# A change to a kernel

A Trainium2 kernel in raw Bass. Each change is traced through the code before it is run; then its result is given, and at the end why.

## The inputs

From the reference program:

~~~python
kernel_name = 'mk_adj_seq_d2_adj_r2_1bf499'
~~~

The reference program's inputs, by name, type and shape:

~~~text
x: float32 [32, 256, 256]
adj: int32 [32, 256, 256]
L0_gnn_Wq: float32 [256, 256]
L0_gnn_Wk: float32 [256, 256]
L0_gnn_Wv: float32 [256, 256]
L0_gnn_Wo: float32 [256, 256]
L0_gnn_bo: float32 [256]
L0_gnn_gamma: float32 [256]
L0_gnn_beta: float32 [256]
L1_gnn_Wq: float32 [256, 256]
L1_gnn_Wk: float32 [256, 256]
L1_gnn_Wv: float32 [256, 256]
L1_gnn_Wo: float32 [256, 256]
L1_gnn_bo: float32 [256]
L1_gnn_gamma: float32 [256]
L1_gnn_beta: float32 [256]
~~~

## The kernel

This version passes the check below.

~~~python
from contextlib import ExitStack
import concourse.bass as bass
from concourse import mybir
F32 = mybir.dt.float32
F32R = mybir.dt.float32r
BF16 = mybir.dt.bfloat16
I32 = mybir.dt.int32
ALU = mybir.AluOpType
ACT = mybir.ActivationFunctionType
P = 128
EPS = 1e-5
MASKED = 2.0 ** 127
LAYERS = 2
FACTORS = ("WqT", "WkT", "WvT", "Wo")
WARM_UP = 5
DMA = 16
class Item:
    def __init__(self, layer, n, b, n2, n4, b4, round, mask):
        self.layer, self.n, self.b = layer, n, b
        self.n2, self.n4, self.b4, self.round = n2, n4, b4, round
        self.mask = mask
def item_order(graphs):
    order = [(0, b) for b in range(5)] + [(1, 0), (1, 1)]
    for b in range(5, graphs - 1):
        order += [(0, b), (1, b - 3)]
    return order[:-1] + [(0, graphs - 1)] + [(1, b) for b in range(graphs - 5, graphs)]
def gnn_two_layers(nc, x, x_t, adj, weights, out):
    B, L, D = x.shape
    LC, DC = L // P, D // P
    assert (LC, DC) == (2, 2)
    ORDER = item_order(B)
    ITEMS = len(ORDER)
    POS = {pair: k for k, pair in enumerate(ORDER)}
    FIRST, BODY = 9, 8
    TURNS = (ITEMS - FIRST - 9) // BODY
    assert all(ORDER[k + BODY * t] == (ORDER[k][0], ORDER[k][1] + BODY // 2 * t)
               for k in range(FIRST - 2, FIRST + BODY + 2) for t in range(TURNS))
    SPARE, SPARE_MASK = (0, B - 5), 4
    DRAIN = 2
    SCALE = -1.0 / float(D) ** 0.5
    ROOT_D = float(D) ** 0.5
    def item(k, turn):
        if not 0 <= k < ITEMS:
            return None
        layer, b = ORDER[k]
        return Item(layer, n=turn * BODY + k, b=turn * (BODY // 2) + b, n2=k % 2, n4=k % 4, b4=b % 4,
                    round=turn + b // 4, mask=SPARE_MASK if b in SPARE and isinstance(turn, int) else b % 4)
    def wait_items(eng, sem, it, lag=0):
        if isinstance(it.n, int) and it.n - lag + 1 <= 0:
            return
        eng.wait_ge(sem, it.n + (1 - lag))
    def run_slots(eng, slot):
        for k in range(FIRST):
            slot(k, 0)
        with eng.Fori(0, TURNS) as turn:
            for k in range(FIRST, FIRST + BODY):
                slot(k, turn)
        for k in range(FIRST + BODY * TURNS, ITEMS + DRAIN):
            slot(k, 0)
    with ExitStack() as ctx:
        def sb(name, shape, dt=F32):
            return ctx.enter_context(nc.sbuf_tensor(name, shape, dt))
        def bank(name):
            return ctx.enter_context(nc.psum_tensor(name, [P, 2, 256], F32))
        def sem(name):
            return ctx.enter_context(nc.semaphore(name))
        ident = sb("ident", [P, P])
        minus_half = sb("minus_half", [P, LC])
        d_eps = sb("d_eps", [P, LC])
        a_hi = [sb(f"a_hi{l}", [P, DC, D], F32R) for l in range(LAYERS)]
        a_lo = [sb(f"a_lo{l}", [P, DC, D], F32R) for l in range(LAYERS)]
        hc_hi = [[sb(f"hc_hi{l}{i}", [P, DC, 2, L], F32R) for i in range(2)] for l in range(LAYERS)]
        hc_lo = [[sb(f"hc_lo{l}{i}", [P, DC, 2, L], F32R) for i in range(2)] for l in range(LAYERS)]
        bo = [sb(f"bo{l}", [P, D]) for l in range(LAYERS)]
        gamma = [sb(f"gamma{l}", [P, D]) for l in range(LAYERS)]
        beta = [sb(f"beta{l}", [P, D]) for l in range(LAYERS)]
        w_in = {(l, w): sb(f"w_{w}{l}", [P, DC, D]) for l in range(LAYERS) for w in FACTORS}
        xt_in = [sb(f"xt_in{i}", [P, DC, L]) for i in range(4)]
        x_in = [sb(f"x_in{i}", [P, LC, D]) for i in range(4)]
        adj_in = [sb(f"adj_in{i}", [P, LC, L], I32) for i in range(4)]
        mask = [sb(f"mask{i}", [P, LC, L], BF16) for i in range(5)]
        x_mid = [sb(f"x_mid{i}", [P, LC, D]) for i in range(4)]
        x_out = sb("x_out", [P, LC, D])
        xt_hi = [sb(f"xt_hi{i}", [P, DC, L], F32R) for i in range(4)]
        xt_lo = [sb(f"xt_lo{i}", [P, DC, L], F32R) for i in range(4)]
        v_hi = [sb(f"v_hi{i}", [P, LC, D], F32R) for i in range(2)]
        v_lo = [sb(f"v_lo{i}", [P, LC, D], F32R) for i in range(2)]
        prob = sb("prob", [P, LC, L])
        pt_hi = sb("pt_hi", [P, LC, L], F32R)
        pt_lo = sb("pt_lo", [P, LC, L], F32R)
        x_bias = [sb(f"x_bias{i}", [P, LC, D]) for i in range(2)]
        y = [sb(f"y{i}", [P, LC, D]) for i in range(2)]
        centred = [sb(f"centred{i}", [P, LC, D]) for i in range(2)]
        normal = [sb(f"normal{i}", [P, LC, D]) for i in range(2)]
        square = [sb(f"square{i}", [P, LC, D]) for i in range(2)]
        neg_max = [sb(f"neg_max{i}", [P, LC]) for i in range(2)]
        row_sum = [sb(f"row_sum{i}", [P, LC]) for i in range(2)]
        row_inv = [sb(f"row_inv{i}", [P, LC]) for i in range(2)]
        y_sum = [sb(f"y_sum{i}", [P, LC]) for i in range(2)]
        neg_mean = [sb(f"neg_mean{i}", [P, LC]) for i in range(2)]
        square_sum = [sb(f"square_sum{i}", [P, LC]) for i in range(2)]
        var_eps = [sb(f"var_eps{i}", [P, LC]) for i in range(2)]
        rstd = [sb(f"rstd{i}", [P, LC]) for i in range(2)]
        ps_xt, ps_h, ps_pt, ps_o, ps_w0, ps_w1 = (
            bank(n) for n in ("ps_xt", "ps_h", "ps_pt", "ps_o", "ps_w0", "ps_w1"))
        ps_sv = ctx.enter_context(nc.psum_tensor("ps_sv", [P, LC, 2, L], F32))
        ps_v = ps_sv[:, :, 1, :]
        ps_w = [ps_w0, ps_w1]
        qk_loaded = [sem(f"qk_loaded{l}") for l in range(LAYERS)]
        vo_loaded = [sem(f"vo_loaded{l}") for l in range(LAYERS)]
        vec_loaded = [sem(f"vec_loaded{l}") for l in range(LAYERS)]
        xt_loaded = [sem(f"xt_loaded{i}") for i in range(4)]
        x_loaded = [sem(f"x_loaded{i}") for i in range(4)]
        adj_loaded = [sem(f"adj_loaded{i}") for i in range(4)]
        stored = sem("stored")
        ident_zero, ident_done, consts_done, gamma_done = (
            sem(n) for n in ("ident_zero", "ident_done", "consts_done", "gamma_done"))
        w_psum, w_hi_done, w_lo_done, c_copied = (
            sem(n) for n in ("w_psum", "w_hi_done", "w_lo_done", "c_copied"))
        h_psum, pt_psum, o_psum = (sem(n) for n in ("h_psum", "pt_psum", "o_psum"))
        sv_psum = [sem(f"sv_psum{c}") for c in range(LC)]
        s_masked = [sem(f"s_masked{c}") for c in range(LC)]
        xt_hi_done, h_hi_done, v_hi_done, pt_hi_done = (
            sem(n) for n in ("xt_hi_done", "h_hi_done", "v_hi_done", "pt_hi_done"))
        xt_lo_done, h_lo_done, v_lo_done, pt_lo_done = (
            sem(n) for n in ("xt_lo_done", "h_lo_done", "v_lo_done", "pt_lo_done"))
        prob_done, inv_done, y_done, mean_done, square_done = (
            sem(n) for n in ("prob_done", "inv_done", "y_done", "mean_done", "square_done"))
        x_bias_done, centred_done, var_done, rstd_done, normal_done = (
            sem(n) for n in ("x_bias_done", "centred_done", "var_done", "rstd_done", "normal_done"))
        mask_done, xt_psum, mid_done, out_done = (sem(n) for n in ("mask_done", "xt_psum", "mid_done", "out_done"))
        last_done = sem("last_done")
        x_rows = x.rearrange("b (c p) d -> b p c d", p=P)
        xt_rows = x_t.rearrange("b (c p) l -> b p c l", p=P)
        adj_rows = adj.rearrange("b (c p) m -> b p c m", p=P)
        out_rows = out.rearrange("b (c p) d -> b p c d", p=P)
        block = ctx.enter_context(nc.Block())
        @block.sync
        def _(sp):
            def load(dst, src, loaded):
                sp.dma_start(dst[:], src).then_inc(loaded, DMA)
            def load_weight(l, w, loaded):
                load(w_in[l, w], weights[l, w].rearrange("(c p) n -> p c n", p=P), loaded[l])
            load_weight(0, "WqT", qk_loaded)
            load_weight(0, "WkT", qk_loaded)
            load(xt_in[0], xt_rows[0], xt_loaded[0])
            load_weight(0, "WvT", vo_loaded)
            load_weight(0, "Wo", vo_loaded)
            load(xt_in[1], xt_rows[1], xt_loaded[1])
            load(adj_in[0], adj_rows[0], adj_loaded[0])
            load(adj_in[1], adj_rows[1], adj_loaded[1])
            load(x_in[0], x_rows[0], x_loaded[0])
            for l in range(LAYERS):
                for tile, name in ((bo, "bo"), (gamma, "gamma"), (beta, "beta")):
                    load(tile[l], weights[l, name].partition_broadcast(P), vec_loaded[l])
                if l == 0:
                    for w in FACTORS:
                        load_weight(1, w, qk_loaded if w in ("WqT", "WkT") else vo_loaded)
                    load(x_in[1], x_rows[1], x_loaded[1])
                    for b in range(2, 4):
                        load(xt_in[b], xt_rows[b], xt_loaded[b])
                        load(adj_in[b], adj_rows[b], adj_loaded[b])
                        load(x_in[b], x_rows[b], x_loaded[b])
            def slot(k, turn):
                old = item(k - 2, turn)
                if old is not None and old.layer == 0 and ORDER[k - 2][1] + 4 < B:
                    wait_items(sp, xt_lo_done, old)
                    load(xt_in[old.b4], xt_rows[old.b + 4], xt_loaded[old.b4])
                    wait_items(sp, x_bias_done, old)
                    load(x_in[old.b4], x_rows[old.b + 4], x_loaded[old.b4])
                    sp.wait_ge(mask_done, old.b + 1)
                    load(adj_in[old.b4], adj_rows[old.b + 4], adj_loaded[old.b4])
                if old is not None and old.layer == 1 and k - 2 < ITEMS - 1:
                    sp.wait_ge(out_done, old.b + 1)
                    sp.dma_start(out_rows[old.b], x_out[:]).then_inc(stored, DMA)
            run_slots(sp, slot)
            sp.wait_ge(stored, DMA * (B - 1))
            for c in range(LC):
                sp.wait_ge(last_done, c + 1)
                sp.dma_start(out_rows[B - 1][:, c, :], x_out[:, c, :]).then_inc(stored, DMA)
            sp.wait_ge(stored, DMA * (B - 1 + LC))
        @block.tensor
        def _(pe):
            def transpose4(dst, src):
                for f in range(2):
                    for r in range(2):
                        last = nc.tensor.transpose(dst[:, f, r * P:(r + 1) * P], src[:, r, f * P:(f + 1) * P],
                                                   ident[:])
                return last
            def product(dst, lhs_hi, lhs_lo, rhs_hi, rhs_lo):
                for r in range(2):
                    rows = slice(r * P, (r + 1) * P)
                    terms = [(h, g, f) for f in range(2)
                             for h, g in ((lhs_lo, rhs_hi), (lhs_hi, rhs_lo), (lhs_hi, rhs_hi))]
                    for i, (h, g, f) in enumerate(terms):
                        last = nc.tensor.matmul(dst[:, r, :], h[:, f, rows], g[:, f, :],
                                                start=(i == 0), stop=(i == len(terms) - 1))
                return last
            def combine_weights(l, i):
                lhs, rhs, loaded = ("WkT", "WqT", qk_loaded) if i == 0 else ("WvT", "Wo", vo_loaded)
                pe.wait_ge(loaded[l], 2 * DMA)
                if l > 0:
                    pe.wait_ge(w_lo_done, 2 * (l - 1) + i + 1)
                for r in range(2):
                    for f in range(2):
                        last = nc.tensor.matmul(ps_w[i][:, r, :], w_in[l, lhs][:, f, r * P:(r + 1) * P],
                                                w_in[l, rhs][:, f, :], start=(f == 0), stop=(f == 1))
                last.then_inc(w_psum, 1)
            pe.wait_ge(ident_done, 1)
            for i in range(WARM_UP):
                nc.tensor.matmul(ps_xt[:, 0, 0:P], ident[:], ident[:], start=True, stop=True)
            combine_weights(0, 0)
            combine_weights(0, 1)
            def project(it, k):
                if k == 0 or k == POS[1, 0]:
                    pe.wait_ge(w_lo_done, 1 if k == 0 else 2 * LAYERS)
                wait_items(pe, xt_lo_done, it)
                wait_items(pe, h_lo_done, it, lag=1)
                product(ps_h, a_hi[it.layer], a_lo[it.layer], xt_hi[it.n4], xt_lo[it.n4]).then_inc(h_psum, 1)
            def scores_and_values(it, k):
                if k == 0:
                    pe.wait_ge(w_lo_done, 2)
                elif k == 1 or k == POS[1, 0]:
                    pe.wait_ge(c_copied, 2 if k == 1 else 2 * LAYERS)
                wait_items(pe, h_lo_done, it)
                wait_items(pe, v_lo_done, it, lag=1)
                xh, xl, hh, hl = xt_hi[it.n4], xt_lo[it.n4], hc_hi[it.layer][it.n2], hc_lo[it.layer][it.n2]
                for c in range(LC):
                    rows = slice(c * P, (c + 1) * P)
                    terms = [(u, w, f) for f in range(DC) for u, w in ((xl, hh), (xh, hl), (xh, hh))]
                    for i, (u, w, f) in enumerate(terms):
                        last = nc.tensor.matmul(ps_sv[:, c, :, :], u[:, f, rows], w[:, f, :, :],
                                                start=(i == 0), stop=(i == len(terms) - 1))
                    last.then_inc(sv_psum[c], 1)
            def slot(k, turn):
                it, before, after, later = (item(k + d, turn) for d in (0, -1, 1, 2))
                if after is not None:
                    project(after, k + 1)
                if k in (1, 2):
                    combine_weights(1, k - 1)
                if before is not None:
                    wait_items(pe, prob_done, before)
                    transpose4(ps_pt, prob).then_inc(pt_psum, 1)
                if later is not None and later.layer == 1:
                    pe.wait_ge(mid_done, later.b + 1)
                    transpose4(ps_xt, x_mid[later.b4]).then_inc(xt_psum, 1)
                if it is not None:
                    scores_and_values(it, k)
                if before is not None:
                    wait_items(pe, pt_lo_done, before)
                    wait_items(pe, v_lo_done, before)
                    wait_items(pe, y_done, before, lag=1)
                    product(ps_o, pt_hi, pt_lo, v_hi[before.n2], v_lo[before.n2]).then_inc(o_psum, 1)
            project(item(0, 0), 0)
            run_slots(pe, slot)
        @block.scalar
        def _(act):
            def split_weights(l):
                act.wait_ge(w_psum, 2 * l + 1)
                nc.scalar.activation(a_hi[l][:], ps_w[0][:], ACT.Copy, scale=SCALE).then_inc(w_hi_done, 1)
                act.wait_ge(w_psum, 2 * l + 2)
                nc.scalar.activation(hc_hi[l][0][:, :, 1, :], ps_w[1][:], ACT.Copy).then_inc(w_hi_done, 1)
            def high_half(it, psum_ready, dst, src, done):
                wait_items(act, psum_ready, it)
                nc.scalar.activation(dst, src, ACT.Copy).then_inc(done, 1)
            def high_half_of_x(it):
                wait_items(act, sv_psum[1], it, lag=4)
                if it.layer == 1:
                    act.wait_ge(xt_psum, it.b + 1)
                    src = ps_xt
                else:
                    act.wait_ge(xt_loaded[it.b4], it.round * DMA + DMA)
                    src = xt_in[it.b4]
                nc.scalar.activation(xt_hi[it.n4][:], src[:], ACT.Copy).then_inc(xt_hi_done, 1)
            def high_half_of_h(it):
                high_half(it, h_psum, hc_hi[it.layer][it.n2][:, :, 0, :], ps_h[:], h_hi_done)
            def slot(k, turn):
                it, before, after, later, old = (item(k + d, turn) for d in (0, -1, 1, 2, -2))
                if later is not None and later.layer == 0:
                    high_half_of_x(later)
                if after is not None:
                    high_half_of_h(after)
                if before is not None:
                    high_half(before, pt_psum, pt_hi[:], ps_pt[:], pt_hi_done)
                if old is not None:
                    wait_items(act, mean_done, old)
                    for c in range(LC):
                        last = nc.scalar.activation(square[old.n2][:, c, :], y[old.n2][:, c, :], ACT.Square,
                                                    bias=neg_mean[old.n2][:, c:c + 1],
                                                    accum_out=square_sum[old.n2][:, c:c + 1])
                    last.then_inc(square_done, 1)
                if later is not None and later.layer == 1:
                    high_half_of_x(later)
                if k == 2:
                    split_weights(1)
                if it is not None:
                    for c in range(LC):
                        wait_items(act, s_masked[c], it)
                        last = nc.scalar.activation(prob[:, c, :], ps_sv[:, c, 0, :], ACT.Exp, scale=-1.0,
                                                    bias=neg_max[it.n2][:, c:c + 1],
                                                    accum_out=row_sum[it.n2][:, c:c + 1])
                    last.then_inc(prob_done, 1)
                    high_half(it, sv_psum[1], v_hi[it.n2][:], ps_v, v_hi_done)
            high_half_of_x(item(0, 0))
            high_half_of_x(item(1, 0))
            split_weights(0)
            high_half_of_h(item(0, 0))
            run_slots(act, slot)
        @block.vector
        def _(dve):
            nc.vector.memset(minus_half[:], -0.5).then_inc(consts_done, 1)
            nc.vector.memset(d_eps[:], D * EPS).then_inc(consts_done, 1)
            def split_weights(l):
                for i, (hi, lo, scale) in enumerate(((a_hi[l][:], a_lo[l][:], SCALE),
                                                     (hc_hi[l][0][:, :, 1, :], hc_lo[l][0][:, :, 1, :], 1.0))):
                    dve.wait_ge(w_hi_done, 2 * l + i + 1)
                    nc.vector.scalar_tensor_tensor(lo, ps_w[i][:], scale, hi.bitcast(F32),
                                                   ALU.mult, ALU.subtract).then_inc(w_lo_done, 1)
            def low_half(it, hi_done, dst, src, hi, done):
                wait_items(dve, hi_done, it)
                nc.vector.tensor_tensor(dst, src, hi.bitcast(F32), ALU.subtract).then_inc(done, 1)
            def low_half_of_h(it):
                low_half(it, h_hi_done, hc_lo[it.layer][it.n2][:, :, 0, :], ps_h[:],
                         hc_hi[it.layer][it.n2][:, :, 0, :], h_lo_done)
            def mask_scores(it, before, c):
                if it is not None:
                    wait_items(dve, sv_psum[c], it)
                    dve.wait_ge(mask_done, it.b + 1)
                if before is not None:
                    last = nc.vector.reciprocal(row_inv[before.n2][:, c:c + 1], row_sum[before.n2][:, c:c + 1])
                    if c == LC - 1:
                        last.then_inc(inv_done, 1)
                if it is not None:
                    nc.vector.tensor_tensor_reduce(out=ps_sv[:, c, 0, :], in0=ps_sv[:, c, 0, :],
                                                   in1=mask[it.mask][:, c, :], scale=1.0, scalar=3.0e38,
                                                   op0=ALU.add, op1=ALU.min,
                                                   accum_out=neg_max[it.n2][:, c:c + 1]).then_inc(s_masked[c], 1)
            def slot(k, turn):
                it, before, after, later, old = (item(k + d, turn) for d in (0, -1, 1, 2, -2))
                if old is not None:
                    wait_items(dve, square_done, old, lag=2)
                    wait_items(dve, inv_done, old)
                    wait_items(dve, o_psum, old)
                    wait_items(dve, x_bias_done, old)
                    for c in range(LC):
                        last = nc.vector.scalar_tensor_tensor(y[old.n2][:, c, :], ps_o[:, c, :],
                                                              row_inv[old.n2][:, c:c + 1], x_bias[old.n2][:, c, :],
                                                              ALU.mult, ALU.add, accum_out=y_sum[old.n2][:, c:c + 1])
                    last.then_inc(y_done, 1)
                    wait_items(dve, y_done, old)
                    nc.vector.tensor_scalar(neg_mean[old.n2][:], y_sum[old.n2][:], -1.0 / D, None,
                                            ALU.mult).then_inc(mean_done, 1)
                if after is not None:
                    low_half_of_h(after)
                if before is not None:
                    low_half(before, pt_hi_done, pt_lo[:], ps_pt[:], pt_hi[:], pt_lo_done)
                mask_scores(it, before, 0)
                if later is not None and later.layer == 1:
                    low_half(later, xt_hi_done, xt_lo[later.n4][:], ps_xt[:], xt_hi[later.n4][:], xt_lo_done)
                mask_scores(it, before, 1)
                if old is not None:
                    wait_items(dve, normal_done, old, lag=2)
                    if k - 2 in (0, POS[1, 0]):
                        dve.wait_ge(gamma_done, ORDER[k - 2][0] + 1)
                    wait_items(dve, mean_done, old)
                    for c in range(LC):
                        last = nc.vector.scalar_tensor_tensor(centred[old.n2][:, c, :], y[old.n2][:, c, :],
                                                              neg_mean[old.n2][:, c:c + 1], gamma[old.layer][:],
                                                              ALU.add, ALU.mult)
                    last.then_inc(centred_done, 1)
                    if k - 2 == ITEMS - 1:
                        wait_items(dve, rstd_done, old)
                        wait_items(dve, centred_done, old)
                        dve.wait_ge(stored, old.b * DMA)
                        for c in range(LC):
                            nc.vector.scalar_tensor_tensor(x_out[:, c, :], centred[old.n2][:, c, :],
                                                           rstd[old.n2][:, c:c + 1], beta[1][:], ALU.mult,
                                                           ALU.add).then_inc(last_done, 1)
                if k == 2:
                    split_weights(1)
                if it is not None:
                    low_half(it, v_hi_done, v_lo[it.n2][:], ps_v, v_hi[it.n2][:], v_lo_done)
                if after is not None and after.layer == 0:
                    make_mask(after)
            def make_mask(it):
                dve.wait_ge(adj_loaded[it.b4], it.round * DMA + DMA)
                nc.vector.tensor_scalar(mask[it.mask][:], adj_in[it.b4][:], 0.0, MASKED, ALU.is_equal,
                                        ALU.mult).then_inc(mask_done, 1)
            split_weights(0)
            low_half_of_h(item(0, 0))
            make_mask(item(0, 0))
            run_slots(dve, slot)
        @block.gpsimd
        def _(pool):
            nc.gpsimd.memset(ident[:], 0.0).then_inc(ident_zero, 1)
            pool.wait_ge(ident_zero, 1)
            nc.gpsimd.affine_select(out=ident[:], in_=ident[:], compare_op=ALU.not_equal, fill=1.0, base=0,
                                    pattern=[[-1, P]], channel_multiplier=1).then_inc(ident_done, 1)
            def scale_gamma(l):
                pool.wait_ge(vec_loaded[l], 3 * DMA)
                nc.gpsimd.tensor_scalar(gamma[l][:], gamma[l][:], ROOT_D, 0.0, ALU.mult,
                                        ALU.add).then_inc(gamma_done, 1)
            def per_row(tile):
                return tile[:].unsqueeze(1).to_broadcast([P, LC, D])
            def low_half_of_x(it):
                wait_items(pool, xt_hi_done, it)
                nc.gpsimd.tensor_tensor(xt_lo[it.n4][:], xt_in[it.b4][:], xt_hi[it.n4][:].bitcast(F32),
                                        ALU.subtract).then_inc(xt_lo_done, 1)
            low_half_of_x(item(0, 0))
            low_half_of_x(item(1, 0))
            def copy_c(l):
                pool.wait_ge(w_lo_done, 2 * l + 2)
                for halves in (hc_hi[l], hc_lo[l]):
                    nc.gpsimd.tensor_copy(halves[1][:, :, 1, :], halves[0][:, :, 1, :].bitcast(F32)).then_inc(c_copied, 1)
            copy_c(0)
            scale_gamma(0)
            pool.wait_ge(consts_done, 2)
            def slot(k, turn):
                it, later, old = item(k, turn), item(k + 2, turn), item(k - 2, turn)
                if later is not None and later.layer == 0:
                    low_half_of_x(later)
                if old is not None:
                    wait_items(pool, square_done, old)
                    nc.gpsimd.tensor_tensor(var_eps[old.n2][:], square_sum[old.n2][:], d_eps[:],
                                            ALU.add).then_inc(var_done, 1)
                    wait_items(pool, var_done, old)
                    nc.gpsimd.tensor_tensor(rstd[old.n2][:], var_eps[old.n2][:], minus_half[:],
                                            ALU.pow).then_inc(rstd_done, 1)
                if it is not None:
                    if it.layer == 0:
                        pool.wait_ge(x_loaded[it.b4], it.round * DMA + DMA)
                    else:
                        pool.wait_ge(mid_done, it.b + 1)
                    wait_items(pool, y_done, it, lag=2)
                    src = x_in[it.b4] if it.layer == 0 else x_mid[it.b4]
                    nc.gpsimd.tensor_tensor(x_bias[it.n2][:], src[:], per_row(bo[it.layer]),
                                            ALU.add).then_inc(x_bias_done, 1)
                if old is not None and k - 2 < ITEMS - 1:
                    z = normal[old.n2]
                    wait_items(pool, rstd_done, old)
                    wait_items(pool, centred_done, old)
                    nc.gpsimd.tensor_tensor(z[:], centred[old.n2][:],
                                            rstd[old.n2][:].unsqueeze(2).to_broadcast([P, LC, D]),
                                            ALU.mult).then_inc(normal_done, 1)
                    wait_items(pool, normal_done, old)
                    if old.layer == 0:
                        if ORDER[k - 2][1] >= 4:
                            pool.wait_ge(xt_psum, old.b - 3)
                        nc.gpsimd.tensor_tensor(x_mid[old.b4][:], z[:], per_row(beta[0]), ALU.add).then_inc(mid_done, 1)
                    else:
                        if not isinstance(old.b, int) or old.b > 0:
                            pool.wait_ge(stored, old.b * DMA)
                        nc.gpsimd.tensor_tensor(x_out[:], z[:], per_row(beta[1]), ALU.add).then_inc(out_done, 1)
                if k == 1:
                    scale_gamma(1)
                if k == 2:
                    copy_c(1)
            run_slots(pool, slot)
_VECTORS = ("bo", "gamma", "beta")
def kernel(**inputs):
    import numpy as _np
    import concourse.bacc as _bacc
    from concourse import mybir as _mybir
    from concourse.bass_utils import run_bass_kernel_spmd as _run
    nc = _bacc.Bacc("TRN2", target_bir_lowering=False, num_devices=1)
    arrays = {}
    def dram_in(name, a):
        a = _np.ascontiguousarray(a)
        arrays[f"in_{name}_dram"] = a
        return nc.dram_tensor(f"in_{name}_dram", a.shape, _mybir.dt.from_np(a.dtype), kind="ExternalInput").ap()
    x, adj = dram_in("x", inputs["x"]), dram_in("adj", inputs["adj"])
    x_t = dram_in("x_t", _np.transpose(inputs["x"], (0, 2, 1)))
    weights = {}
    for l in range(LAYERS):
        for w in FACTORS:
            a = inputs[f"L{l}_gnn_{w[:2]}"]
            weights[l, w] = dram_in(f"L{l}_{w}", _np.transpose(a) if w.endswith("T") else a)
        for w in _VECTORS:
            weights[l, w] = dram_in(f"L{l}_{w}", inputs[f"L{l}_gnn_{w}"])
    out = nc.dram_tensor("out_dram", inputs["x"].shape, _mybir.dt.float32, kind="ExternalOutput").ap()
    gnn_two_layers(nc, x, x_t, adj, weights, out)
    r = _run(nc, [arrays], core_ids=[0])
    return r.results[0]["out_dram"]
~~~

## The check

Each version is built for the chip and then run in the instruction-level simulator with its race detector on. The run must end, and the outputs must be finite and agree with the reference within bounds. A version can fail by a data race, a semaphore race, a deadlock, NaN or inf, wrong values, a read of memory that it has not written, or a refusal by the build. The simulator fills memory that was never written with NaN and refuses most reads of bytes that still belong to an earlier tile. The race detector takes semaphore waits and drains, with what follows from them, as order. Queue order serves between TensorE's matmuls and transposes, except in the row-tile case below; on another engine it does not order a compute instruction's write after an earlier compute instruction's read, whatever the distance. It also counts as data races, when nothing orders them, two engines on one PSUM bank and 32-partition quadrant, reads included; two matmuls from different row tiles of one tiling mode into one bank and quadrant; and two Pool instructions in which different Q7 cores both read or both write the same 16 partitions, the cores being counted from each operand's start partition. A wait on an engine's compute instruction covers its earlier compute instructions. Most reads of SBUF or PSUM bytes last written under another tensor's name are refused, padding included.

## Change 1, to the kernel above

~~~diff
--- before.py
+++ after.py
@@ -101,11 +101,10 @@
         square_sum = [sb(f"square_sum{i}", [P, LC]) for i in range(2)]
         var_eps = [sb(f"var_eps{i}", [P, LC]) for i in range(2)]
         rstd = [sb(f"rstd{i}", [P, LC]) for i in range(2)]
-        ps_xt, ps_h, ps_pt, ps_o, ps_w0, ps_w1 = (
-            bank(n) for n in ("ps_xt", "ps_h", "ps_pt", "ps_o", "ps_w0", "ps_w1"))
-        ps_sv = ctx.enter_context(nc.psum_tensor("ps_sv", [P, LC, 2, L], F32))
-        ps_v = ps_sv[:, :, 1, :]
-        ps_w = [ps_w0, ps_w1]
+        ps_xt, ps_h, ps_pt, ps_o = (bank(n) for n in ("ps_xt", "ps_h", "ps_pt", "ps_o"))
+        ps_sv = [ctx.enter_context(nc.psum_tensor(f"ps_sv{i}", [P, LC, 2, L], F32)) for i in range(2)]
+        ps_w = [[ps_sv[1][:, 0], ps_sv[1][:, 1]], [ps_xt[:], ps_sv[0][:, 0]]]
+        last_out = normal[(ITEMS - 1) % 2]
         qk_loaded = [sem(f"qk_loaded{l}") for l in range(LAYERS)]
         vo_loaded = [sem(f"vo_loaded{l}") for l in range(LAYERS)]
         vec_loaded = [sem(f"vec_loaded{l}") for l in range(LAYERS)]
@@ -115,8 +114,7 @@
         stored = sem("stored")
         ident_zero, ident_done, consts_done, gamma_done = (
             sem(n) for n in ("ident_zero", "ident_done", "consts_done", "gamma_done"))
-        w_psum, w_hi_done, w_lo_done, c_copied = (
-            sem(n) for n in ("w_psum", "w_hi_done", "w_lo_done", "c_copied"))
+        w_psum, w_hi_done, w_lo_done = (sem(n) for n in ("w_psum", "w_hi_done", "w_lo_done"))
         h_psum, pt_psum, o_psum = (sem(n) for n in ("h_psum", "pt_psum", "o_psum"))
         sv_psum = [sem(f"sv_psum{c}") for c in range(LC)]
         s_masked = [sem(f"s_masked{c}") for c in range(LC)]
@@ -134,6 +132,8 @@
         xt_rows = x_t.rearrange("b (c p) l -> b p c l", p=P)
         adj_rows = adj.rearrange("b (c p) m -> b p c m", p=P)
         out_rows = out.rearrange("b (c p) d -> b p c d", p=P)
+        def h_bank(k):
+            return ps_xt if k == 1 else ps_h
         block = ctx.enter_context(nc.Block())
         @block.sync
         def _(sp):
@@ -141,26 +141,37 @@
                 sp.dma_start(dst[:], src).then_inc(loaded, DMA)
             def load_weight(l, w, loaded):
                 load(w_in[l, w], weights[l, w].rearrange("(c p) n -> p c n", p=P), loaded[l])
+            def load_xt(b):
+                load(xt_in[b], xt_rows[b], xt_loaded[b])
+            def load_adj(b):
+                load(adj_in[b], adj_rows[b], adj_loaded[b])
+            def load_x(b):
+                load(x_in[b], x_rows[b], x_loaded[b])
+            def load_vectors(l):
+                for tile, name in ((bo, "bo"), (gamma, "gamma"), (beta, "beta")):
+                    load(tile[l], weights[l, name].partition_broadcast(P), vec_loaded[l])
             load_weight(0, "WqT", qk_loaded)
             load_weight(0, "WkT", qk_loaded)
-            load(xt_in[0], xt_rows[0], xt_loaded[0])
+            load_xt(0)
             load_weight(0, "WvT", vo_loaded)
             load_weight(0, "Wo", vo_loaded)
-            load(xt_in[1], xt_rows[1], xt_loaded[1])
-            load(adj_in[0], adj_rows[0], adj_loaded[0])
-            load(adj_in[1], adj_rows[1], adj_loaded[1])
-            load(x_in[0], x_rows[0], x_loaded[0])
-            for l in range(LAYERS):
-                for tile, name in ((bo, "bo"), (gamma, "gamma"), (beta, "beta")):
-                    load(tile[l], weights[l, name].partition_broadcast(P), vec_loaded[l])
-                if l == 0:
-                    for w in FACTORS:
-                        load_weight(1, w, qk_loaded if w in ("WqT", "WkT") else vo_loaded)
-                    load(x_in[1], x_rows[1], x_loaded[1])
-                    for b in range(2, 4):
-                        load(xt_in[b], xt_rows[b], xt_loaded[b])
-                        load(adj_in[b], adj_rows[b], adj_loaded[b])
-                        load(x_in[b], x_rows[b], x_loaded[b])
+            load_xt(1)
+            load_adj(0)
+            load_xt(2)
+            load_x(0)
+            load_weight(1, "WqT", qk_loaded)
+            load_weight(1, "WkT", qk_loaded)
+            load_vectors(0)
+            load_adj(1)
+            load_xt(3)
+            load_x(1)
+            load_adj(2)
+            load_weight(1, "WvT", vo_loaded)
+            load_weight(1, "Wo", vo_loaded)
+            load_x(2)
+            load_adj(3)
+            load_x(3)
+            load_vectors(1)
             def slot(k, turn):
                 old = item(k - 2, turn)
                 if old is not None and old.layer == 0 and ORDER[k - 2][1] + 4 < B:
@@ -174,10 +185,9 @@
                     sp.wait_ge(out_done, old.b + 1)
                     sp.dma_start(out_rows[old.b], x_out[:]).then_inc(stored, DMA)
             run_slots(sp, slot)
-            sp.wait_ge(stored, DMA * (B - 1))
             for c in range(LC):
                 sp.wait_ge(last_done, c + 1)
-                sp.dma_start(out_rows[B - 1][:, c, :], x_out[:, c, :]).then_inc(stored, DMA)
+                sp.dma_start(out_rows[B - 1][:, c, :], last_out[:, c, :]).then_inc(stored, DMA)
             sp.wait_ge(stored, DMA * (B - 1 + LC))
         @block.tensor
         def _(pe):
@@ -199,11 +209,13 @@
             def combine_weights(l, i):
                 lhs, rhs, loaded = ("WkT", "WqT", qk_loaded) if i == 0 else ("WvT", "Wo", vo_loaded)
                 pe.wait_ge(loaded[l], 2 * DMA)
-                if l > 0:
-                    pe.wait_ge(w_lo_done, 2 * (l - 1) + i + 1)
+                if (l, i) == (1, 0):
+                    pe.wait_ge(h_lo_done, 2)
+                if (l, i) == (1, 1):
+                    pe.wait_ge(v_lo_done, 3)
                 for r in range(2):
                     for f in range(2):
-                        last = nc.tensor.matmul(ps_w[i][:, r, :], w_in[l, lhs][:, f, r * P:(r + 1) * P],
+                        last = nc.tensor.matmul(ps_w[l][i][:, r, :], w_in[l, lhs][:, f, r * P:(r + 1) * P],
                                                 w_in[l, rhs][:, f, :], start=(f == 0), stop=(f == 1))
                 last.then_inc(w_psum, 1)
             pe.wait_ge(ident_done, 1)
@@ -213,35 +225,41 @@
             combine_weights(0, 1)
             def project(it, k):
                 if k == 0 or k == POS[1, 0]:
-                    pe.wait_ge(w_lo_done, 1 if k == 0 else 2 * LAYERS)
+                    pe.wait_ge(w_lo_done, 1 if k == 0 else 4)
                 wait_items(pe, xt_lo_done, it)
                 wait_items(pe, h_lo_done, it, lag=1)
-                product(ps_h, a_hi[it.layer], a_lo[it.layer], xt_hi[it.n4], xt_lo[it.n4]).then_inc(h_psum, 1)
+                product(h_bank(k), a_hi[it.layer], a_lo[it.layer], xt_hi[it.n4], xt_lo[it.n4]).then_inc(h_psum, 1)
             def scores_and_values(it, k):
                 if k == 0:
                     pe.wait_ge(w_lo_done, 2)
-                elif k == 1 or k == POS[1, 0]:
-                    pe.wait_ge(c_copied, 2 if k == 1 else 2 * LAYERS)
+                elif k == 1:
+                    pe.wait_ge(w_lo_done, 3)
+                elif k == 4:
+                    pe.wait_ge(w_lo_done, 6)
                 wait_items(pe, h_lo_done, it)
-                wait_items(pe, v_lo_done, it, lag=1)
+                wait_items(pe, v_lo_done, it, lag=2)
                 xh, xl, hh, hl = xt_hi[it.n4], xt_lo[it.n4], hc_hi[it.layer][it.n2], hc_lo[it.layer][it.n2]
                 for c in range(LC):
                     rows = slice(c * P, (c + 1) * P)
                     terms = [(u, w, f) for f in range(DC) for u, w in ((xl, hh), (xh, hl), (xh, hh))]
                     for i, (u, w, f) in enumerate(terms):
-                        last = nc.tensor.matmul(ps_sv[:, c, :, :], u[:, f, rows], w[:, f, :, :],
+                        last = nc.tensor.matmul(ps_sv[it.n2][:, c, :, :], u[:, f, rows], w[:, f, :, :],
                                                 start=(i == 0), stop=(i == len(terms) - 1))
                     last.then_inc(sv_psum[c], 1)
             def slot(k, turn):
                 it, before, after, later = (item(k + d, turn) for d in (0, -1, 1, 2))
                 if after is not None:
                     project(after, k + 1)
-                if k in (1, 2):
-                    combine_weights(1, k - 1)
+                if k == 1:
+                    combine_weights(1, 0)
                 if before is not None:
                     wait_items(pe, prob_done, before)
                     transpose4(ps_pt, prob).then_inc(pt_psum, 1)
+                if k == 3:
+                    combine_weights(1, 1)
                 if later is not None and later.layer == 1:
+                    if k + 2 == POS[1, 0]:
+                        pe.wait_ge(w_lo_done, 4)
                     pe.wait_ge(mid_done, later.b + 1)
                     transpose4(ps_xt, x_mid[later.b4]).then_inc(xt_psum, 1)
                 if it is not None:
@@ -255,11 +273,12 @@
             run_slots(pe, slot)
         @block.scalar
         def _(act):
-            def split_weights(l):
+            def split_a(l):
                 act.wait_ge(w_psum, 2 * l + 1)
-                nc.scalar.activation(a_hi[l][:], ps_w[0][:], ACT.Copy, scale=SCALE).then_inc(w_hi_done, 1)
+                nc.scalar.activation(a_hi[l][:], ps_w[l][0], ACT.Copy, scale=SCALE).then_inc(w_hi_done, 1)
+            def split_c(l, i):
                 act.wait_ge(w_psum, 2 * l + 2)
-                nc.scalar.activation(hc_hi[l][0][:, :, 1, :], ps_w[1][:], ACT.Copy).then_inc(w_hi_done, 1)
+                nc.scalar.activation(hc_hi[l][i][:, :, 1, :], ps_w[l][1], ACT.Copy).then_inc(w_hi_done, 1)
             def high_half(it, psum_ready, dst, src, done):
                 wait_items(act, psum_ready, it)
                 nc.scalar.activation(dst, src, ACT.Copy).then_inc(done, 1)
@@ -272,14 +291,17 @@
                     act.wait_ge(xt_loaded[it.b4], it.round * DMA + DMA)
                     src = xt_in[it.b4]
                 nc.scalar.activation(xt_hi[it.n4][:], src[:], ACT.Copy).then_inc(xt_hi_done, 1)
-            def high_half_of_h(it):
-                high_half(it, h_psum, hc_hi[it.layer][it.n2][:, :, 0, :], ps_h[:], h_hi_done)
+            def high_half_of_h(it, k):
+                high_half(it, h_psum, hc_hi[it.layer][it.n2][:, :, 0, :], h_bank(k)[:], h_hi_done)
             def slot(k, turn):
                 it, before, after, later, old = (item(k + d, turn) for d in (0, -1, 1, 2, -2))
-                if later is not None and later.layer == 0:
+                if k > 0 and later is not None and later.layer == 0:
                     high_half_of_x(later)
                 if after is not None:
-                    high_half_of_h(after)
+                    high_half_of_h(after, k + 1)
+                if k == 0:
+                    split_c(0, 1)
+                    high_half_of_x(later)
                 if before is not None:
                     high_half(before, pt_psum, pt_hi[:], ps_pt[:], pt_hi_done)
                 if old is not None:
@@ -292,35 +314,42 @@
                 if later is not None and later.layer == 1:
                     high_half_of_x(later)
                 if k == 2:
-                    split_weights(1)
+                    split_a(1)
+                if k == 3:
+                    split_c(1, 0)
+                    split_c(1, 1)
                 if it is not None:
                     for c in range(LC):
+                        if c == LC - 1:
+                            high_half(it, sv_psum[1], v_hi[it.n2][:], ps_sv[it.n2][:, :, 1, :], v_hi_done)
                         wait_items(act, s_masked[c], it)
-                        last = nc.scalar.activation(prob[:, c, :], ps_sv[:, c, 0, :], ACT.Exp, scale=-1.0,
+                        last = nc.scalar.activation(prob[:, c, :], ps_sv[it.n2][:, c, 0, :], ACT.Exp, scale=-1.0,
                                                     bias=neg_max[it.n2][:, c:c + 1],
                                                     accum_out=row_sum[it.n2][:, c:c + 1])
                     last.then_inc(prob_done, 1)
-                    high_half(it, sv_psum[1], v_hi[it.n2][:], ps_v, v_hi_done)
             high_half_of_x(item(0, 0))
             high_half_of_x(item(1, 0))
-            split_weights(0)
-            high_half_of_h(item(0, 0))
+            split_a(0)
+            split_c(0, 0)
+            high_half_of_h(item(0, 0), 0)
             run_slots(act, slot)
         @block.vector
         def _(dve):
             nc.vector.memset(minus_half[:], -0.5).then_inc(consts_done, 1)
             nc.vector.memset(d_eps[:], D * EPS).then_inc(consts_done, 1)
-            def split_weights(l):
-                for i, (hi, lo, scale) in enumerate(((a_hi[l][:], a_lo[l][:], SCALE),
-                                                     (hc_hi[l][0][:, :, 1, :], hc_lo[l][0][:, :, 1, :], 1.0))):
-                    dve.wait_ge(w_hi_done, 2 * l + i + 1)
-                    nc.vector.scalar_tensor_tensor(lo, ps_w[i][:], scale, hi.bitcast(F32),
-                                                   ALU.mult, ALU.subtract).then_inc(w_lo_done, 1)
+            def split_a(l):
+                dve.wait_ge(w_hi_done, 3 * l + 1)
+                nc.vector.scalar_tensor_tensor(a_lo[l][:], ps_w[l][0], SCALE, a_hi[l][:].bitcast(F32),
+                                               ALU.mult, ALU.subtract).then_inc(w_lo_done, 1)
+            def split_c(l, i):
+                dve.wait_ge(w_hi_done, 3 * l + 2 + i)
+                nc.vector.tensor_tensor(hc_lo[l][i][:, :, 1, :], ps_w[l][1],
+                                        hc_hi[l][i][:, :, 1, :].bitcast(F32), ALU.subtract).then_inc(w_lo_done, 1)
             def low_half(it, hi_done, dst, src, hi, done):
                 wait_items(dve, hi_done, it)
                 nc.vector.tensor_tensor(dst, src, hi.bitcast(F32), ALU.subtract).then_inc(done, 1)
-            def low_half_of_h(it):
-                low_half(it, h_hi_done, hc_lo[it.layer][it.n2][:, :, 0, :], ps_h[:],
+            def low_half_of_h(it, k):
+                low_half(it, h_hi_done, hc_lo[it.layer][it.n2][:, :, 0, :], h_bank(k)[:],
                          hc_hi[it.layer][it.n2][:, :, 0, :], h_lo_done)
             def mask_scores(it, before, c):
                 if it is not None:
@@ -331,7 +360,7 @@
                     if c == LC - 1:
                         last.then_inc(inv_done, 1)
                 if it is not None:
-                    nc.vector.tensor_tensor_reduce(out=ps_sv[:, c, 0, :], in0=ps_sv[:, c, 0, :],
+                    nc.vector.tensor_tensor_reduce(out=ps_sv[it.n2][:, c, 0, :], in0=ps_sv[it.n2][:, c, 0, :],
                                                    in1=mask[it.mask][:, c, :], scale=1.0, scalar=3.0e38,
                                                    op0=ALU.add, op1=ALU.min,
                                                    accum_out=neg_max[it.n2][:, c:c + 1]).then_inc(s_masked[c], 1)
@@ -351,13 +380,11 @@
                     nc.vector.tensor_scalar(neg_mean[old.n2][:], y_sum[old.n2][:], -1.0 / D, None,
                                             ALU.mult).then_inc(mean_done, 1)
                 if after is not None:
-                    low_half_of_h(after)
+                    low_half_of_h(after, k + 1)
+                if k == 0:
+                    split_c(0, 1)
                 if before is not None:
                     low_half(before, pt_hi_done, pt_lo[:], ps_pt[:], pt_hi[:], pt_lo_done)
-                mask_scores(it, before, 0)
-                if later is not None and later.layer == 1:
-                    low_half(later, xt_hi_done, xt_lo[later.n4][:], ps_xt[:], xt_hi[later.n4][:], xt_lo_done)
-                mask_scores(it, before, 1)
                 if old is not None:
                     wait_items(dve, normal_done, old, lag=2)
                     if k - 2 in (0, POS[1, 0]):
@@ -371,23 +398,31 @@
                     if k - 2 == ITEMS - 1:
                         wait_items(dve, rstd_done, old)
                         wait_items(dve, centred_done, old)
-                        dve.wait_ge(stored, old.b * DMA)
+                        dve.wait_ge(out_done, old.b - 1)
                         for c in range(LC):
-                            nc.vector.scalar_tensor_tensor(x_out[:, c, :], centred[old.n2][:, c, :],
+                            nc.vector.scalar_tensor_tensor(last_out[:, c, :], centred[old.n2][:, c, :],
                                                            rstd[old.n2][:, c:c + 1], beta[1][:], ALU.mult,
                                                            ALU.add).then_inc(last_done, 1)
+                mask_scores(it, before, 0)
+                if later is not None and later.layer == 1:
+                    low_half(later, xt_hi_done, xt_lo[later.n4][:], ps_xt[:], xt_hi[later.n4][:], xt_lo_done)
+                mask_scores(it, before, 1)
                 if k == 2:
-                    split_weights(1)
+                    split_a(1)
+                if k == 3:
+                    split_c(1, 0)
+                    split_c(1, 1)
                 if it is not None:
-                    low_half(it, v_hi_done, v_lo[it.n2][:], ps_v, v_hi[it.n2][:], v_lo_done)
+                    low_half(it, v_hi_done, v_lo[it.n2][:], ps_sv[it.n2][:, :, 1, :], v_hi[it.n2][:], v_lo_done)
                 if after is not None and after.layer == 0:
                     make_mask(after)
             def make_mask(it):
                 dve.wait_ge(adj_loaded[it.b4], it.round * DMA + DMA)
                 nc.vector.tensor_scalar(mask[it.mask][:], adj_in[it.b4][:], 0.0, MASKED, ALU.is_equal,
                                         ALU.mult).then_inc(mask_done, 1)
-            split_weights(0)
-            low_half_of_h(item(0, 0))
+            split_a(0)
+            split_c(0, 0)
+            low_half_of_h(item(0, 0), 0)
             make_mask(item(0, 0))
             run_slots(dve, slot)
         @block.gpsimd
@@ -408,11 +443,6 @@
                                         ALU.subtract).then_inc(xt_lo_done, 1)
             low_half_of_x(item(0, 0))
             low_half_of_x(item(1, 0))
-            def copy_c(l):
-                pool.wait_ge(w_lo_done, 2 * l + 2)
-                for halves in (hc_hi[l], hc_lo[l]):
-                    nc.gpsimd.tensor_copy(halves[1][:, :, 1, :], halves[0][:, :, 1, :].bitcast(F32)).then_inc(c_copied, 1)
-            copy_c(0)
             scale_gamma(0)
             pool.wait_ge(consts_done, 2)
             def slot(k, turn):
@@ -426,15 +456,6 @@
                     wait_items(pool, var_done, old)
                     nc.gpsimd.tensor_tensor(rstd[old.n2][:], var_eps[old.n2][:], minus_half[:],
                                             ALU.pow).then_inc(rstd_done, 1)
-                if it is not None:
-                    if it.layer == 0:
-                        pool.wait_ge(x_loaded[it.b4], it.round * DMA + DMA)
-                    else:
-                        pool.wait_ge(mid_done, it.b + 1)
-                    wait_items(pool, y_done, it, lag=2)
-                    src = x_in[it.b4] if it.layer == 0 else x_mid[it.b4]
-                    nc.gpsimd.tensor_tensor(x_bias[it.n2][:], src[:], per_row(bo[it.layer]),
-                                            ALU.add).then_inc(x_bias_done, 1)
                 if old is not None and k - 2 < ITEMS - 1:
                     z = normal[old.n2]
                     wait_items(pool, rstd_done, old)
@@ -451,10 +472,17 @@
                         if not isinstance(old.b, int) or old.b > 0:
                             pool.wait_ge(stored, old.b * DMA)
                         nc.gpsimd.tensor_tensor(x_out[:], z[:], per_row(beta[1]), ALU.add).then_inc(out_done, 1)
+                if it is not None:
+                    if it.layer == 0:
+                        pool.wait_ge(x_loaded[it.b4], it.round * DMA + DMA)
+                    else:
+                        pool.wait_ge(mid_done, it.b + 1)
+                    wait_items(pool, y_done, it, lag=2)
+                    src = x_in[it.b4] if it.layer == 0 else x_mid[it.b4]
+                    nc.gpsimd.tensor_tensor(x_bias[it.n2][:], src[:], per_row(bo[it.layer]),
+                                            ALU.add).then_inc(x_bias_done, 1)
                 if k == 1:
                     scale_gamma(1)
-                if k == 2:
-                    copy_c(1)
             run_slots(pool, slot)
 _VECTORS = ("bo", "gamma", "beta")
 def kernel(**inputs):
~~~

### Trace

1. Hunks, in the diff's order.
- PSUM: `ps_w0`, `ps_w1` and the single `ps_sv` go. `ps_sv` becomes two tensors. `ps_w` now aliases `ps_sv[1][:, 0]`, `ps_sv[1][:, 1]`, `ps_xt[:]` and `ps_sv[0][:, 0]`. `last_out` aliases a `normal` buffer.
- Semaphores: `c_copied` goes. `h_bank(1)` is `ps_xt`.
- SP: load order changes; the `stored` wait before the last stores goes; their source becomes `last_out`.
- PE: `combine_weights` gets waits `h_lo_done` 2 and `v_lo_done` 3, and (1,1) moves to slot 3. `project` uses `h_bank`. `scores_and_values` uses `ps_sv[it.n2]`, with lag 2 and `w_lo_done` 3 and 6. The first transpose of a layer 1 item waits for `w_lo_done` 4.
- ACT: `split_weights` becomes `split_a` and `split_c(l, i)`. The high half of V moves between the two Exp instructions.
- DVE: the same splits. `centred` moves before `mask_scores`. The last output goes to `last_out`, with an `out_done` wait.
- Pool: `copy_c` goes, and `x_bias` moves to after the `x_mid`/`x_out` work.

2. PSUM space. Four `bank` tensors take 2 x 256 x 4 = 2048 bytes each. Each `ps_sv[i]` takes 2 x 2 x 256 x 4 = 4096 bytes, two banks. The total is 4 + 4 = 8 banks, which is exactly what exists. Chunk c of `ps_sv[i]` is one whole bank, with scores in its first half and V in its second. The ACT and DVE operands stay fp32 PSUM reads, and each DVE split has one PSUM input.

3. Prologue. PE writes `ps_sv[1]` chunks 0 and 1 (`w_psum` 1, 2). ACT `split_a(0)` and `split_c(0, 0)` give `w_hi_done` 1, 2. DVE waits for 3*0+1 = 1 and 3*0+2+0 = 2, and gives `w_lo_done` 1, 2. ACT may run `split_c(0, 0)` while DVE runs `split_a(0)`, but those are chunk 1 and chunk 0, different banks.

4. Does ACT's `split_c(0, 1)` in slot 0 meet DVE's `split_c(0, 0)` on chunk 1 of `ps_sv[1]`? ACT first passes `h_psum` >= 2. PE's `project` of item 1 waits for `h_lo_done` >= 1, and DVE issues that increment after `split_c(0, 0)`. A wait on an engine's compute instruction covers its earlier compute instructions, so these reads are ordered. DVE's `split_c(0, 1)` then waits for `w_hi_done` >= 3.

5. Can slot 0 be reached? `project(item 1)` needs `xt_lo_done` 2 (Pool prologue) and `h_lo_done` 1. Scores of item 0 need `w_lo_done` 2 and `h_lo_done` 1; `v_lo_done` with lag 2 gives 0 - 2 + 1 = -1, so no wait. PE therefore fills both chunks of `ps_sv[0]` and raises `sv_psum[0]` and `sv_psum[1]` to 1. No cycle stands in front of that point.

6. Item 0 on ACT, slot 0, in order: wait `s_masked[0]` >= 1; Exp of chunk 0; then at c = 1 `high_half(it, sv_psum[1], v_hi[it.n2][:], ps_sv[it.n2][:, :, 1, :], v_hi_done)`; then wait `s_masked[1]` >= 1; Exp of chunk 1. The V copy spans chunks 0 and 1, so it reads the bank of chunk 1. Its only waits are `sv_psum[1]` >= 1 and what came earlier, namely `s_masked[0]`.

7. Item 0 on DVE: `mask_scores(it, before, 1)` waits for `sv_psum[1]` >= 1 and `mask_done`, then reads and writes `ps_sv[0][:, 1, 0, :]`, and only then increments `s_masked[1]`. Does anything order it against the ACT copy of step 6? DVE does not wait for `v_hi_done` until the V low half, which comes later. ACT does not wait for `s_masked[1]` until after the copy. Both become free on the same `sv_psum[1]` increment. The bytes are disjoint (scores half, V half), but bank and all four quadrants are shared. The Trainium skill's PSUM page says ScalarE and VectorE on one bank and quadrant collide even at disjoint columns. This pair is an unordered bank conflict.

8. In the code before, the copy came after both Exp instructions. It therefore came after the `s_masked[1]` wait, which ordered it behind the chunk 1 mask.

9. The same move opens a second pair. DVE's V low half reads `ps_sv[0][:, :, 1, :]` after `v_hi_done` >= 1. ACT's Exp of chunk 1 now follows the increment of `v_hi_done`, so it may read chunk 1's bank at the same time. Its wait on `s_masked[1]` does not cover the low half, which DVE issues afterwards. Previously `v_hi_done` covered both Exp instructions.

10. Middle and last trips. For a body item such as n = 9, `it.n2` = 1 and the same two pairs arise in `ps_sv[1]`, with waits at 10. The last item, in slot ITEMS - 1, has them too. Double buffering separates consecutive items only; it does not separate mask and V copy of one item.

11. `ps_xt` uses. PE's `combine_weights(1, 0)` waits for `h_lo_done` 2, so item 1's H has been read by ACT and DVE. `split_a(1)` raises `w_hi_done` to 4, and DVE waits for 3 + 1 = 4 and gives `w_lo_done` 4. PE waits for 4 before the first transpose (k = 3, POS[1, 0] = 5). This reuse is closed.

12. `combine_weights(1, 1)` in slot 3 writes `ps_sv[0][:, 0]` after `v_lo_done` >= 3 and `prob_done` >= 3. Item 2, the last user of `ps_sv[0]`, is finished. Item 4 overwrites it after `w_lo_done` >= 6. Inside slot 3, though, ACT runs `split_c(1, 0)` and `split_c(1, 1)` in a row, both reading that one bank. DVE's `split_c(1, 0)` waits only for `w_hi_done` >= 5, so it may overlap ACT's second read. Nothing like step 4's chain stands between them; this is a third unordered pair, met later.

13. `c_copied` removal. `hc_hi[0][1]` and `hc_lo[0][1]` are written by `split_c(0, 1)`; scores of item 1 wait for `w_lo_done` 3. Layer 1's halves are covered by the wait for 6 at k = 4, before item 5. No unwritten read results.

14. Tail. DVE's write to `last_out` follows `out_done` >= B - 2, so Pool's reader of `normal` for graph B - 3, the same parity, is done. The last stores wait for `last_done`, and the final `stored` total is still 16(B - 1 + 2).

15. Pool's `x_bias` of item k now follows `centred_done` of item k - 2. DVE issues that `centred` before `mask_scores` of item k and needs only older `x_bias` values, so no cycle appears.

16. Ranking. The pair of steps 6 and 7 is met first, in slot 0, and no wait chain orders it. Steps 9 and 12 follow. The build seems able to accept the operands, and no deadlock precedes slot 0. The forecast is a data race reported on a PSUM bank of `ps_sv[0]`, between the ACT copy of V and the DVE mask of chunk 1.

Verdict before the run: it fails with a data race (chance of passing: 3 in 100).

### Result

The version failed with a data race.

~~~text
PsumBankConflict: PSUM bank conflict (core 0): DVE READ(ps_sv0) and the earlier Activation READ(ps_sv0) both use PSUM bank 5, partitions 0-31, and nothing orders them: the earlier instruction is Activation instruction #10 and engine DVE is only synchronized with Activation instructions through #7.
Prior Instruction I-1968 : ACT Activation wait:S[sv_psum1]>=1 out=[dt.float32r@v_hi0_set:[[512, 128], [1, 512]]] in=[dt.float32@ps_sv0_set+256:[[1024, 128], [512, 2], [1, 256]], 0, 1, 0] func=ActivationFunctionType.Copy  update:S[v_hi_done]++1
Current Instruction I-2543 : DVE TENSOR_TENSOR_REDUCE_ADD_MIN wait:S[mask_done]>=1 out=[dt.float32@ps_sv0_set+512:[[1024, 128], [1, 256]], dt.float32@neg_max0_set+1:[[2, 128], [1, 1]]] in=[dt.float32@ps_sv0_set+512:[[1024, 128], [1, 256]], dt.bfloat16@mask4_set+256:[[512, 128], [1, 256]], 300000000000000000000000000000000000000, 1] isa_opcode=174 verify=True op_name=TENSOR_TENSOR_REDUCE_ADD_MIN rd1_en=True subdim=0 shape=CustomDveShape.TTSS imm2=0.0 row=1 perf_max=0 stateful=False 
~~~

## Trying a fix

Steps 6 and 7 found it: DVE `I-2543` masks chunk 1 of `ps_sv0` in bank 5 while Activation #10, `I-1968`, copies V, and DVE knows Activation only through #7. Restoring the copy's place also mends step 9; step 12 needs DVE to await both layer 1 copies.

~~~diff
--- before.py
+++ after.py
@@ -321,6 +321,4 @@
                 if it is not None:
                     for c in range(LC):
-                        if c == LC - 1:
-                            high_half(it, sv_psum[1], v_hi[it.n2][:], ps_sv[it.n2][:, :, 1, :], v_hi_done)
                         wait_items(act, s_masked[c], it)
                         last = nc.scalar.activation(prob[:, c, :], ps_sv[it.n2][:, c, 0, :], ACT.Exp, scale=-1.0,
@@ -328,4 +326,5 @@
                                                     accum_out=row_sum[it.n2][:, c:c + 1])
                     last.then_inc(prob_done, 1)
+                    high_half(it, sv_psum[1], v_hi[it.n2][:], ps_sv[it.n2][:, :, 1, :], v_hi_done)
             high_half_of_x(item(0, 0))
             high_half_of_x(item(1, 0))
@@ -343,5 +342,5 @@
                                                ALU.mult, ALU.subtract).then_inc(w_lo_done, 1)
             def split_c(l, i):
-                dve.wait_ge(w_hi_done, 3 * l + 2 + i)
+                dve.wait_ge(w_hi_done, 3 * l + 2 + max(i, l))
                 nc.vector.tensor_tensor(hc_lo[l][i][:, :, 1, :], ps_w[l][1],
                                         hc_hi[l][i][:, :, 1, :].bitcast(F32), ALU.subtract).then_inc(w_lo_done, 1)
~~~

The V copy now follows both `s_masked` waits, and `v_hi_done` again covers both Exp instructions. For layer 0 the split waits stay 2 and 3; for layer 1 both become 6, which Activation reaches without waiting for those DVE splits, so no cycle arises. The double-buffered PSUM and the removed copies stay. The remaining risk is an unordered pair elsewhere in the large change, which the early report may have hidden. Chance of passing: 88 in 100.

The patched version passed the check.

The run confirms all three hunks together, not each alone, and the patched version was not run on a chip. The patch cures the pairs by ordering them. It gives up the change's move of the V copy ahead of the chunk 1 Exp, and DVE's layer 1 `split_c(1, 0)` overlapping ACT's `split_c(1, 1)`. The latter overlap was itself the conflict of step 12, so any order between the two ends it; ACT could instead wait for `w_lo_done` 5 before `split_c(1, 1)`.

## Why change 1 failed

The rule comes from the stated check: two engines on one PSUM bank and 32-partition quadrant need an order, reads included. Before the change, the `s_masked[1]` wait stood ahead of the copy, and the copy's `v_hi_done` stood behind both Exps.

A chip would be harmed too if the two overlap: the Trainium skill's PSUM page says that ScalarE and VectorE collide even on disjoint columns, and that colliding reads mostly get wrong data. It adds that a write colliding only with a read landed intact, and ACT only reads this bank, so the harm to expect is in the reads.

The trace in hindsight. The forecast was right, and steps 6 and 7 decided it.

The failing run settles only this pair. The pairs of step 9 (Exp of chunk 1 against the V low half) and step 12 (ACT's `split_c(1, 1)` against DVE's `split_c(1, 0)`) were not run to a report. The patched version has neither: `v_hi_done` now follows both Exps, and DVE's layer 1 `split_c` calls wait for `w_hi_done` 6. Its pass is consistent with steps 5 and 15, which found no deadlock.

To carry over. When a PSUM access, read or write, moves across a semaphore wait or increment on its engine, list every bank and 32-partition quadrant that the whole access pattern spans. Check that every other engine's access to each is still ordered, even where the bytes are disjoint.
